# A change to a kernel

A Trainium2 kernel in Tile for eight cores. Each change is traced through the code before it is run; then its result is given, and at the end why.

## The inputs

From the reference program:

~~~python
kernel_name = 'mk_xattn_seq_d1_seqx_r4_00811d'
~~~

The reference program's inputs, by name, type and shape, before any split over the cores:

~~~text
x: bfloat16 [4, 512, 256]
ctx_1024: bfloat16 [4, 512, 256]
L0_xattn_ln_q_g: bfloat16 [256]
L0_xattn_ln_q_b: bfloat16 [256]
L0_xattn_ln_k_g: bfloat16 [256]
L0_xattn_ln_k_b: bfloat16 [256]
L0_xattn_ln_v_g: bfloat16 [256]
L0_xattn_ln_v_b: bfloat16 [256]
L0_xattn_w_q: bfloat16 [256, 256]
L0_xattn_w_k: bfloat16 [256, 256]
L0_xattn_w_v: bfloat16 [256, 256]
L0_xattn_w_fc: bfloat16 [256, 256]
L0_xattn_b_fc: bfloat16 [256]
~~~

## The kernel

This version passes the check below.

~~~python
from contextlib import ExitStack
from concourse import bass, mybir
from concourse.libnrt import (
    PhysicalAddress,
    get_dma_mask_from_physical,
    logical_to_physical_core_id,
)
from concourse.masks import make_identity
ACT = mybir.ActivationFunctionType
ALU = mybir.AluOpType
AX = mybir.AxisListType
BF = mybir.dt.bfloat16
F32 = mybir.dt.float32
ENG = mybir.EngineType
EPS = 1e-5
def input_shard_spec():
    return {
        "x": (("core_a", "core_b"), "hbm", None),
        "ctx_1024": (("core_a", "core_b"), None, None),
    }
def kernel(tc, ins, outs):
    nc = tc.nc
    out = outs[0]
    P = "L0_xattn_"
    xf = ins["x"][:].rearrange("b s d -> (b s) d").rearrange("(t p) d -> p t d", t=2)
    cf = ins["ctx_1024"][:].rearrange("b s d -> (b s) d").rearrange("(t p) d -> p t d", t=4)
    ov = out[:].rearrange("b s d -> (b s) d").rearrange("(r t p) d -> t p r d", r=8, t=2)
    with (
        tc.sbuf_pool(name="sb", bufs=1) as sb,
        tc.tile_pool(name="pp", bufs=16) as pp,
        tc.psum_pool(name="psA", bufs=2) as psA,
        tc.psum_pool(name="psM", bufs=2) as psM,
        tc.manual_schedule(engines={ENG.PE, ENG.Activation, ENG.DVE, ENG.Pool}),
    ):
        stack = ExitStack()
        gath = [sb.tile([128, 8, 256], BF, name=f"gath{t}") for t in range(2)]
        cc_cm = tc.collective(replica_groups=[list(range(8))], shared_outs=[g[:] for g in gath], sems=4)
        xx = sb.tile([128, 2, 256], BF, name="xx")
        cx = [sb.tile([128, 2, 256], BF, name=f"cx{t}") for t in range(2)]
        W = {n: sb.tile([128, 2, 256], BF, name=n) for n in ("w_q", "w_k", "w_v", "w_fc")}
        NG = 5
        gbq = sb.tile([4, 128], BF, name="gbq")
        gbk = sb.tile([2, 128], BF, name="gbk")
        gbv = sb.tile([4, 128], BF, name="gbv")
        bfc = sb.tile([128, 256], BF, name="bfc")
        def wload(n):
            nc.sync.dma_start(out=W[n][:], in_=ins[P + n][:].rearrange("(t p) d -> p t d", p=128))
        nc.sync.dma_start(out=xx[:], in_=xf)
        nc.sync.dma_start(out=cx[0][:], in_=cf[:, 0:2, :])
        wload("w_q")
        wload("w_k")
        nc.sync.dma_start(out=cx[1][:], in_=cf[:, 2:4, :])
        nc.scalar.preload_act_table_set("natural_log_exp_and_others")
        warm = sb.tile([128, 512], BF, name="warm")
        nc.vector.memset(warm[:], 0.0)
        eps = sb.tile([128, 2], F32, name="eps")
        nc.vector.memset(eps[:, 0:1], EPS)
        nc.vector.memset(eps[:, 1:2], -0.5)
        WT = {}
        for n in ("w_q", "w_k"):
            WT[n] = sb.tile([128, 2, 4, 4, 32], BF, name=n + "T")
            nc.vector.memset(WT[n][:], 0.0)
        for n in ("w_v", "w_fc"):
            WT[n] = sb.tile([128, 2, 256], BF, name=n + "T")
        vaug = [sb.tile([128, 16, 17], BF, name=f"vaug{t}") for t in range(4)]
        for t in range(4):
            nc.vector.memset(vaug[t][:, :, 16:17], 1.0)
        ident = sb.tile([128, 128], BF, name="ident")
        GQ, BQ, GK, GV, BV = range(NG)
        gnames = ("ln_q_g", "ln_q_b", "ln_k_g", "ln_v_g", "ln_v_b")
        gdst = (gbq[0:2, :], gbq[2:4, :], gbk[:], gbv[0:2, :], gbv[2:4, :])
        def gload(i):
            nc.gpsimd.dma_start(out=gdst[i], in_=ins[P + gnames[i]][:].rearrange("(t p) -> t p", p=128))
        for i in range(3):
            gload(i)
        make_identity(nc, ident[:])
        gload(3)
        for n in ("w_v", "w_fc"):
            nc.gpsimd.dma_start(out=W[n][:], in_=ins[P + n][:].rearrange("(t p) d -> p t d", p=128))
        psH_cm = tc.psum_pool(name="psH", bufs=1)
        psH = psH_cm.__enter__()
        wps = psH.tile([128, 512], F32, tag="wps", name="wps")
        def keep_warm(n, wps):
            for z in range(n):
                nc.tensor.matmul(wps[:], warm[:, 0:128], warm[:], start=True, stop=True)
        for z in range(42):
            nc.tensor.matmul(wps[:, 0:8], warm[:, 0:128], warm[:, 0:8], start=True, stop=True)
        keep_warm(3, wps)
        nc.tensor.matmul(wps[:, 0:224], warm[:, 0:128], warm[:, 0:224], start=True, stop=True)
        order = [("x", 0), ("c", 0), ("x", 1), ("c", 1), ("c", 2), ("c", 3)]
        idx = {k: i for i, k in enumerate(order)}
        src = {("x", t): xx[:, t, :] for t in range(2)} | {("c", t): cx[t // 2][:, t % 2, :] for t in range(4)}
        nrm = {k: sb.tile([128, 256], BF, name=f"nrm{k[0]}{k[1]}") for k in order}
        st = sb.tile([128, 6, 6], F32, name="st")
        mv = sb.tile([128, 6, 2], F32, name="mv")
        ve = sb.tile([128, 6], F32, name="ve")
        rstd = sb.tile([128, 6], F32, name="rstd")
        def bn(k):
            nc.vector.bn_stats(out=st[:, idx[k], :], in_=src[k])
        def aggr(k):
            nc.vector.bn_aggr(out=mv[:, idx[k], :], in_=st[:, idx[k], :])
        def rs_act(k):
            i = idx[k]
            nc.scalar.activation(ve[:, i : i + 1], mv[:, i, 1:2], ACT.Ln, bias=eps[:, 0:1])
            nc.scalar.activation(rstd[:, i : i + 1], ve[:, i : i + 1], ACT.Exp, scale=-0.5)
        def rs(k):
            i = idx[k]
            nc.gpsimd.tensor_tensor(out=ve[:, i : i + 1], in0=mv[:, i, 1:2], in1=eps[:, 0:1], op=ALU.add)
            nc.gpsimd.tensor_tensor(out=rstd[:, i : i + 1], in0=ve[:, i : i + 1], in1=eps[:, 1:2], op=ALU.pow)
        def norm(k):
            i = idx[k]
            nc.vector.tensor_scalar(
                out=nrm[k][:], in0=src[k], scalar1=mv[:, i, 0:1], scalar2=rstd[:, i : i + 1],
                op0=ALU.subtract, op1=ALU.mult,
            )
        def transp(dst, k):
            for hf in range(2):
                nc.tensor.transpose(dst[:, hf, :], nrm[k][:, hf * 128 : (hf + 1) * 128], ident[:])
        def wtransp(dst, n):
            for hf in range(2):
                for t in range(2):
                    nc.tensor.transpose(
                        dst[:, hf, t * 128 : (t + 1) * 128], W[n][:, t, hf * 128 : (hf + 1) * 128], ident[:]
                    )
        xqT = [sb.tile([128, 2, 128], BF, name=f"xqT{t}") for t in range(2)]
        cT = [sb.tile([128, 2, 128], BF, name=f"cT{t}") for t in range(4)]
        QT = [sb.tile([128, 4, 128], BF, name=f"QT{t}") for t in range(2)]
        KTall = sb.tile([128, 4, 4, 128], BF, name="KT")
        KT = [KTall[:, t] for t in range(4)]
        gsc = sb.tile([128, 2 * NG], F32, name="gsc")
        gsb = sb.tile([128, 2], BF, name="gsb")
        def g(i, hf):
            return gsc[:, 2 * i + hf : 2 * i + hf + 1]
        def proj(dst, wt, rhs):
            for gg in range(4):
                for hf in range(2):
                    nc.tensor.matmul(
                        dst[:, gg, :], wt[:, hf, gg].rearrange("p i c -> p (i c)"), rhs[:, hf, :],
                        start=(hf == 0), stop=(hf == 1),
                    )
        vps, cps, kps = {}, {}, {}
        def v_pe(t):
            vps[t] = psM.tile([128, 256], F32, tag="m", name="vp")
            for hf in range(2):
                nc.tensor.matmul(vps[t][:], cT[t][:, hf, :], WT["w_v"][:, hf, :], start=(hf == 0), stop=(hf == 1))
        def v_out(t):
            nc.vector.tensor_copy(vaug[t][:, :, 0:16], vps[t][:].rearrange("p (h d) -> p h d", h=16))
        def c_pe(t):
            cps[t] = psM.tile([128, 2, 128], BF, tag="m", name="cp")
            transp(cps[t], ("c", t))
        def c_out(t):
            nc.vector.tensor_copy(cT[t][:], cps[t][:])
        def k_pe(t):
            kps[t] = psM.tile([128, 4, 128], F32, tag="m", name="kp")
            proj(kps[t], WT["w_k"], cT[t])
        def k_out(t):
            nc.vector.tensor_copy(KT[t], kps[t][:])
        def xaff(eng, t, xp, hf):
            if eng is nc.scalar:
                eng.activation(xqT[t][:, hf, :], xp, ACT.Identity, bias=g(BQ, hf), scale=g(GQ, hf))
            else:
                eng.tensor_scalar(
                    out=xqT[t][:, hf, :], in0=xp, scalar1=g(GQ, hf), scalar2=g(BQ, hf),
                    op0=ALU.mult, op1=ALU.add,
                )
        pad = "p (g i c) -> p g i c"
        gps = psM.tile([128, 4], BF, tag="m", name="gps")
        nc.tensor.transpose(gps[:], gbq[:], ident[0:4, 0:4])
        wqp = psH.tile([128, 2, 256], BF, name="wqp")
        wkp = [psH.tile([128, 256], BF, name=f"wkp{hf}") for hf in range(2)]
        xp0 = [psA.tile([128, 128], BF, tag="av", name=f"xp{hf}") for hf in range(2)]
        def wk_pe(hf):
            for t in range(2):
                nc.tensor.transpose(
                    wkp[hf][:, t * 128 : (t + 1) * 128], W["w_k"][:, t, hf * 128 : (hf + 1) * 128], ident[:]
                )
        bn(("x", 0))
        aggr(("x", 0))
        rs_act(("x", 0))
        bn(("c", 0))
        aggr(("c", 0))
        rs_act(("c", 0))
        nc.vector.tensor_copy(gsc[:, 0:4], gps[:])
        wtransp(wqp, "w_q")
        wk_pe(0)
        norm(("x", 0))
        nc.scalar.copy(
            WT["w_q"][:, :, :, :, 1:17], wqp[:].rearrange("p t (g i c) -> p t g i c", g=4, i=4)
        )
        bn(("x", 1))
        for hf in range(2):
            nc.tensor.transpose(xp0[hf][:], nrm[("x", 0)][:, hf * 128 : (hf + 1) * 128], ident[:])
        norm(("c", 0))
        aggr(("x", 1))
        rs(("x", 1))
        gload(4)
        wk_pe(1)
        gpk = psM.tile([128, 2], BF, tag="m", name="gpk")
        nc.tensor.transpose(gpk[:], gbk[:], ident[0:2, 0:2])
        cp = psM.tile([128, 2, 128], BF, tag="m", name="cp")
        transp(cp, ("c", 0))
        xaff(nc.vector, 0, xp0[0][:], 0)
        xaff(nc.scalar, 0, xp0[1][:], 1)
        nc.vector.tensor_copy(gsc[:, 4:6], gpk[:])
        nc.vector.tensor_scalar(
            out=WT["w_k"][:, 0, :, :, 1:17], in0=wkp[0][:].rearrange(pad, g=4, i=4),
            scalar1=g(GK, 0), scalar2=None, op0=ALU.mult,
        )
        nc.scalar.activation(
            WT["w_k"][:, 1, :, :, 1:17], wkp[1][:].rearrange(pad, g=4, i=4), ACT.Copy, scale=g(GK, 1)
        )
        nc.vector.tensor_copy(cT[0][:], cp[:])
        qp = psA.tile([128, 4, 128], F32, tag="av", name="qp")
        proj(qp, WT["w_q"], xqT[0])
        nc.scalar.copy(QT[0][:], qp[:])
        bn(("c", 1))
        norm(("x", 1))
        aggr(("c", 1))
        rs(("c", 1))
        kpa = psA.tile([128, 2, 128], F32, tag="av", name="kpa")
        kpb = psH.tile([128, 2, 128], F32, tag="wps", name="kpb")
        for gg in range(4):
            for hf in range(2):
                nc.tensor.matmul(
                    (kpa, kpb)[gg // 2][:, gg % 2, :], WT["w_k"][:, hf, gg].rearrange("p i c -> p (i c)"),
                    cT[0][:, hf, :], start=(hf == 0), stop=(hf == 1),
                )
        nc.vector.tensor_copy(KT[0][:, 0:2], kpa[:])
        nc.scalar.copy(KT[0][:, 2:4], kpb[:])
        xp1 = [psM.tile([128, 128], BF, tag="m", name=f"xq{hf}") for hf in range(2)]
        for hf in range(2):
            nc.tensor.transpose(xp1[hf][:], nrm[("x", 1)][:, hf * 128 : (hf + 1) * 128], ident[:])
        psH_cm.__exit__(None, None, None)
        psS = stack.enter_context(tc.psum_pool(name="psS", bufs=2))
        chunks = []
        for kt in range(2):
            for q in range(2):
                for ip in range(2):
                    chunks.append((q, 0, 128, ip, [0, 1, 2, 3], [kt]))
        for gp in range(2):
            for ip in range(2):
                chunks.append((0, 0, 128, ip, [2 * gp, 2 * gp + 1], [2, 3]))
        for gp in range(2):
            for ip in range(2):
                chunks.append((1, 0, 128, ip, [2 * gp, 2 * gp + 1], [2, 3]))
        NC = len(chunks)
        sps, pts = {}, {}
        def fill_bank(n):
            if av[0] is None:
                av_bank(0)
            for z in range(n):
                nc.tensor.matmul(bank[0][:], warm[:, 0:128], warm[:], start=True, stop=True, skip_group_check=True)
        busy = (10, 12, 14, 15)
        def score(n, sp=None):
            q, q0, qn, ip, gs, kts = chunks[n]
            if sp is None:
                sp = psS.tile([128, 2, 512], F32, tag="s", name="sp")
            j = 0
            for kt in kts:
                for gg in gs:
                    for b in range(2):
                        i = 2 * ip + b
                        rows = slice(32 * i, 32 * i + 32)
                        nc.tensor.matmul(
                            sp[:, b, j * qn : (j + 1) * qn], KT[kt][rows, gg, :], QT[q][rows, gg, q0 : q0 + qn],
                            start=True, stop=True, tile_position=(32 * i, 0),
                        )
                    for b in range(2 if n in busy else 0):
                        i = 2 - 2 * ip + b
                        rows = slice(32 * i, 32 * i + 32)
                        nc.tensor.matmul(
                            spare[b][:, 0:200], warm[rows, 0:128], warm[rows, 0:200],
                            start=False, stop=True, tile_position=(32 * i, 0), skip_group_check=True,
                        )
                    j += 1
            return sp
        def expo(n, sp=None):
            q, q0, qn, ip, gs, kts = chunks[n]
            sp = sp or sps[n]
            w = len(gs) * len(kts) * qn
            pt = pp.tile([128, 2, 512], BF, tag="pt", name="pt")
            nc.scalar.activation(pt[:, :, 0:w], sp[:, :, 0:w], ACT.Exp, scale=0.25)
            pts[n] = pt
        av, spare, bank = [None, None], [None, None], [None, None]
        def av_bank(q):
            bank[q] = psA.tile([128, 512], F32, tag="av", name="av")
            av[q] = bank[q][:, 0:272].rearrange("p (h d) -> p h d", d=17)
            spare[q] = bank[q][:, 272:512]
        def fill(q, n=1):
            for z in range(n):
                nc.tensor.matmul(
                    spare[q][:, 32:240], warm[:, 0:128], warm[:, 32:240],
                    start=False, stop=True, skip_group_check=True,
                )
        late = [None]
        def late_bank():
            late[0] = psS.tile([128, 2, 512], F32, tag="s", name="late")[:, 0, 0:136].rearrange("p (h d) -> p h d", d=17)
        def attv(n, groups=range(4)):
            q, q0, qn, ip, gs, kts = chunks[n]
            first = n == 2 * q
            if av[q] is None:
                av_bank(q)
            j = 0
            for kt in kts:
                for gg in gs:
                    for b in range(2 if gg in groups else 0):
                        h = 4 * gg + 2 * ip + b
                        dst = late[0][:, h - 8, :] if q and gg >= 2 else av[q][:, h, :]
                        nc.tensor.matmul(
                            dst, pts[n][:, b, j * qn : (j + 1) * qn], vaug[kt][:, h, :],
                            start=first, stop=(kt == 3), skip_group_check=True,
                        )
                        first = False
                    j += 1
        vb = sb.tile([128, 2], F32, name="vb")
        res = sb.tile([128, 256], F32, name="res")
        rec, cs, ct, fot = {}, {}, {}, {}
        pieces = [(0, 0, 128), (1, 0, 128)]
        for z in range(2):
            rec[z] = sb.tile([128, 16, 1], F32, name=f"rec{z}")
            cs[z] = sb.tile([128, 16, 16], BF, name=f"cs{z}")
            ct[z] = [sb.tile([128, 128], BF, name=f"ct{z}{c}") for c in range(2)]
        def normalise(z, lo, hi, acc=None):
            hs = slice(lo, hi)
            acc = av[z][:, hs] if acc is None else acc
            nc.vector.reciprocal(rec[z][:, hs, :], acc[:, :, 16:17])
            nc.vector.tensor_tensor(
                out=cs[z][:, hs, :], in0=acc[:, :, 0:16], in1=rec[z][:, hs, :].to_broadcast([128, hi - lo, 16]),
                op=ALU.mult,
            )
        def fc_t(z, c, eng=None):
            q, q0, qn = pieces[z]
            r = slice(q0, q0 + qn)
            ctp = psM.tile([128, 128], BF, tag="m", name="ctp")
            nc.tensor.transpose(
                ctp[:, 0:qn], cs[z][r].rearrange("p h d -> p (h d)")[:, c * 128 : (c + 1) * 128], ident[r, r]
            )
            if eng is nc.scalar:
                eng.activation(ct[z][c][:], ctp[:], ACT.Identity, bias=vb[:, c : c + 1])
            else:
                nc.vector.tensor_scalar(
                    out=ct[z][c][:], in0=ctp[:], scalar1=vb[:, c : c + 1], scalar2=None, op0=ALU.add
                )
        def fc_m(z, c):
            q, q0, qn = pieces[z]
            r = slice(q0, q0 + qn)
            if c == 0:
                fot[z] = psM.tile([128, 256], F32, tag="m", name="fo")
            if c == 0 and z:
                for k, t in enumerate((xx[:, 1, :], bfc[:])):
                    nc.tensor.matmul(fot[z][:], ident[:], t, start=(k == 0), stop=False)
            nc.tensor.matmul(
                fot[z][r, :], ct[z][c][:, 0:qn], WT["w_fc"][:, c, :], start=(c == 0 and not z), stop=(c == 1),
                **({} if qn == 128 else {"tile_position": (0, q0)}),
            )
        def add(z):
            q, q0, qn = pieces[z]
            r = slice(q0, q0 + qn)
            if z:
                nc.vector.tensor_copy(gath[1][:, 0, 0:144], fot[z][:, 0:144])
                nc.scalar.copy(gath[1][:, 0, 144:256], fot[z][:, 144:256])
            else:
                nc.vector.tensor_tensor(out=gath[0][:, 0, :], in0=fot[z][:], in1=res[:], op=ALU.add)
        parts = [[(0, 128)], [(0, 64), (64, 128)]]
        def send(z):
            for arm in tc.SwitchCoreId([ENG.Pool, ENG.SP], n=512):
                rank = arm.logical % 8
                dst_l = arm.logical - rank
                src_p = int(arm) % 128
                dst_p = logical_to_physical_core_id(dst_l, arm.node_id_4, trn_type="TRN2")
                pa = PhysicalAddress.from_phys(dst_p, node_id=arm.node_id_4)
                if not rank:
                    cc.wait_entry_barrier(synchronizes=[])
                for k, (a, b) in enumerate(parts[z]):
                    sem = cc.sems[z + k]
                    if rank:
                        mask = get_dma_mask_from_physical(src_p, dst_p)
                        cc.remote_dma(
                            gath[z][a:b, rank, :], gath[z][a:b, 0, :], remote_sem=sem,
                            pid=pa.pnc, routing_id=pa.rid, dma_engine_mask=mask, local_sem=cc.sems[3],
                        )
                    else:
                        n = 0
                        for rr in range(1, 8):
                            sp_ = logical_to_physical_core_id(dst_l + rr, arm.node_id_4, trn_type="TRN2")
                            n += bin(get_dma_mask_from_physical(sp_, dst_p)).count("1")
                        cc.wait_inc(sem, n, acquire=[gath[z][a:b]])
                        nc.sync.dma_start(out=ov[z][a:b], in_=gath[z][a:b])
                if rank and z:
                    cc.wait_inc(
                        cc.sems[3], 3 * bin(mask).count("1"),
                        acquire_for_writing=[gath[0][:, 0, :], gath[1][:, 0, :]], block_collective=True,
                    )
        LIMIT = 300.0
        blk = sb.tile([128, 4], BF, name="blk")
        ones = sb.tile([128, 1], BF, name="ones")
        sq = [sb.tile([128, 4, 128], BF, name=f"sq{j}") for j in range(6)]
        nmax = sb.tile([128, 1], F32, name="nmax")
        over = sb.tile([128, 1], BF, name="over")
        flag = sb.tile([1, 1], mybir.dt.int32, name="flag")
        def square(j, eng=None):
            t = (QT[0][:], QT[1][:], *KT)[j]
            (eng or nc.gpsimd).tensor_tensor(out=sq[j][:], in0=t, in1=t, op=ALU.mult)
        def sqmax(j, k):
            nc.vector.tensor_tensor(out=sq[j][:], in0=sq[j][:], in1=sq[k][:], op=ALU.max)
        def sqnorms():
            nps = psM.tile([128, 32], F32, tag="m", name="nps")
            for c, j in enumerate((0, 2)):
                for gg in range(4):
                    nc.tensor.matmul(
                        nps[:, 16 * c + 4 * gg : 16 * c + 4 * gg + 4], sq[j][:, gg, :], blk[:], start=True, stop=True
                    )
            nc.vector.tensor_reduce(out=nmax[:], in_=nps[:], axis=AX.X, op=ALU.max)
            nc.vector.tensor_scalar(out=over[:], in0=nmax[:], scalar1=LIMIT, scalar2=None, op0=ALU.is_gt)
        def raise_flag():
            bp = psM.tile([1, 1], F32, tag="m", name="bp")
            nc.tensor.matmul(bp[:], over[:], ones[:], start=True, stop=True)
            nc.vector.tensor_scalar(out=flag[:], in0=bp[:], scalar1=0.5, scalar2=None, op0=ALU.is_gt)
        def shift_rows_and_redo():
            e0 = sb.tile([128, 1], F32, name="e0")
            idv = ident[:].rearrange("p (i c) -> p i c", c=32)
            e1 = sb.tile([128, 2], F32, name="e1")
            for z, c in enumerate((0, 17)):
                nc.vector.tensor_reduce(out=e1[:, z : z + 1], in_=idv[:, :, c], axis=AX.X, op=ALU.add)
            nc.vector.tensor_tensor(out=e0[:], in0=e1[:, 0:1], in1=e1[:, 1:2], op=ALU.add)
            mx = sb.tile([128, 2, 4, 4], F32, name="mx")
            qg = [sb.tile([128, 128], BF, name=f"qg{q}") for q in range(2)]
            kg = sb.tile([128, 4, 128], BF, name="kg")
            def group(gd):
                for q in range(2):
                    nc.scalar.copy(qg[q][:], QT[q][:, gd, :].rearrange("p o k -> p (o k)"))
                nc.scalar.copy(kg[:], KTall[:, :, gd, :].rearrange("p t o k -> p t (o k)"))
            with tc.For_i(0, 4) as gi:
                gd = bass.ds(gi, 1)
                group(gd)
                for q in range(2):
                    for i in range(4):
                        rows = slice(32 * i, 32 * i + 32)
                        ps = psM.tile([128, 4, 128], F32, tag="m", name="smax")
                        nc.tensor.matmul(
                            ps[:], qg[q][rows, :], kg[rows],
                            start=True, stop=True, tile_position=(32 * i, 0),
                        )
                        nc.vector.tensor_reduce(out=mx[:, q, i, gd], in_=ps[:], axis=AX.XY, op=ALU.max)
            for q in range(2):
                hi = sb.tile([128, 4, 4], BF, name=f"hi{q}")
                mxp = sb.tile([128, 4, 4, 32], BF, name=f"mxp{q}")
                nc.gpsimd.memset(mxp[:], 0.0)
                nc.vector.tensor_scalar(out=hi[:], in0=mx[:, q], scalar1=-1.0, scalar2=None, op0=ALU.mult)
                nc.vector.tensor_copy(mxp[:, :, :, 0], hi[:].rearrange("p i g -> p g i"))
                nc.vector.scalar_tensor_tensor(
                    out=mxp[:, :, :, 17], in0=mx[:, q].rearrange("p i g -> p g i"), scalar=-1.0,
                    in1=hi[:].rearrange("p i g -> p g i"), op0=ALU.mult, op1=ALU.subtract,
                )
                ps = psM.tile([128, 4, 128], BF, tag="m", name="smt")
                for gg in range(4):
                    nc.tensor.transpose(ps[:, gg, :], mxp[:, gg].rearrange("p i c -> p (i c)"), ident[:])
                nc.vector.tensor_tensor(out=QT[q][:], in0=QT[q][:], in1=ps[:], op=ALU.add)
            nc.vector.tensor_scalar(out=KTall[:], in0=KTall[:], scalar1=e0[:], scalar2=None, op0=ALU.add)
            for q in range(2):
                nc.tensor.matmul(
                    av[q].rearrange("p h d -> p (h d)"), warm[:, 0:128], warm[:, 0:272],
                    start=True, stop=True, skip_group_check=True,
                )
            with tc.For_i(0, 4) as gi:
                gd = bass.ds(gi, 1)
                group(gd)
                for ip in range(2):
                    for q in range(2):
                        sp = sps[NC - 1]
                        for kt in range(4):
                            for b in range(2):
                                i = 2 * ip + b
                                rows = slice(32 * i, 32 * i + 32)
                                nc.tensor.matmul(
                                    sp[:, b, kt * 128 : (kt + 1) * 128],
                                    kg[rows, kt, :], qg[q][rows, :],
                                    start=True, stop=True, tile_position=(32 * i, 0),
                                )
                        pt = pp.tile([128, 2, 512], BF, tag="pt", name="pt")
                        nc.scalar.activation(pt[:], sp[:], ACT.Exp, scale=0.25)
                        for kt in range(4):
                            for b in range(2):
                                i = 2 * ip + b
                                nc.tensor.matmul(
                                    av[q].rearrange("p (g i) d -> p g i d", i=4)[:, gd, i, :].rearrange("p o d -> p (o d)"),
                                    pt[:, b, kt * 128 : (kt + 1) * 128],
                                    vaug[kt][:].rearrange("p (g i) d -> p g i d", i=4)[:, gd, i, :].rearrange("p o d -> p (o d)"),
                                    start=False, stop=True, skip_group_check=True,
                                )
            for q in range(2):
                normalise(q, 0, 16)
            fc_t(0, 0, nc.scalar)
            fc_t(0, 1, nc.scalar)
            fc_m(0, 0)
            fc_m(0, 1)
            add(0)
            fc_t(1, 0, nc.scalar)
        def S(n):
            sps[n] = score(n)
        def w_pe(n, b):
            for hf in range(2):
                for t in range(2):
                    nc.tensor.matmul(
                        bank[b][:, hf * 256 + t * 128 : hf * 256 + t * 128 + 128],
                        W[n][:, t, hf * 128 : (hf + 1) * 128], ident[:],
                        start=(hf + t == 0), stop=True, skip_group_check=True,
                    )
        def wv_out(hf):
            nc.vector.tensor_scalar(
                out=WT["w_v"][:, hf, :], in0=bank[1][:, hf * 256 : hf * 256 + 256],
                scalar1=g(GV, hf), scalar2=None, op0=ALU.mult,
            )
        S(0)
        S(1)
        xaff(nc.vector, 1, xp1[0][:], 0)
        xaff(nc.scalar, 1, xp1[1][:], 1)
        expo(0)
        square(0)
        bn(("c", 2))
        norm(("c", 1))
        aggr(("c", 2))
        rs(("c", 2))
        bn(("c", 3))
        qp1 = psM.tile([128, 4, 128], F32, tag="m", name="qp1")
        proj(qp1, WT["w_q"], xqT[1])
        c_pe(1)
        fill_bank(1)
        for z in range(10):
            nc.tensor.matmul(bank[0][:, 0:8], warm[:, 0:128], warm[:, 0:8], start=True, stop=True, skip_group_check=True)
        w_pe("w_fc", 0)
        av_bank(1)
        nc.tensor.matmul(bank[1][:, 0:4], gbv[:], ident[0:4, 0:4], start=True, stop=True, skip_group_check=True)
        nc.vector.tensor_copy(QT[1][:], qp1[:])
        expo(1)
        aggr(("c", 3))
        rs(("c", 3))
        c_out(1)
        nc.vector.tensor_copy(gsc[:, 6:10], bank[1][:, 0:4])
        nc.gpsimd.tensor_copy(gsb[:], gsc[:, 2 * BV : 2 * BV + 2])
        S(2)
        k_pe(1)
        S(3)
        expo(2)
        nc.vector.memset(ones[:], 1.0)
        nc.vector.tensor_reduce(
            out=blk[:], in_=ident[:].rearrange("p (i c) -> p i c", c=32), axis=AX.X, op=ALU.max
        )
        norm(("c", 2))
        square(1, nc.vector)
        c_pe(2)
        w_pe("w_v", 1)
        k_out(1)
        square(2)
        square(3)
        norm(("c", 3))
        c_out(2)
        S(4)
        expo(3)
        c_pe(3)
        wv_out(0)
        c_out(3)
        wv_out(1)
        nc.vector.tensor_copy(WT["w_fc"][:], bank[0][:].rearrange("p (h d) -> p h d", h=2))
        S(5)
        k_pe(2)
        k_out(2)
        square(4)
        expo(4)
        S(6)
        k_pe(3)
        sqmax(0, 1)
        k_out(3)
        expo(5)
        S(7)
        v_pe(0)
        v_out(0)
        square(5, nc.vector)
        cc = cc_cm.__enter__()
        nc.gpsimd.dma_start(out=bfc[:], in_=ins[P + "b_fc"][:].unsqueeze(0).to_broadcast([128, 256]))
        nc.gpsimd.tensor_tensor(out=res[:], in0=xx[:, 0, :], in1=bfc[:], op=ALU.add)
        expo(6)
        S(8)
        v_pe(1)
        v_out(1)
        wvr = sb.tile([128, 2, 256], BF, name="wvr")
        nc.vector.tensor_copy(wvr[:], bank[1][:].rearrange("p (h d) -> p h d", h=2))
        attv(0)
        expo(7)
        S(9)
        attv(1)
        attv(4)
        expo(8)
        S(10)
        sqmax(2, 3)
        sqmax(4, 5)
        sqmax(2, 4)
        v_pe(2)
        v_out(2)
        attv(5)
        expo(9)
        S(11)
        v_pe(3)
        v_out(3)
        sqnorms()
        expo(10)
        S(12)
        attv(8)
        expo(11)
        S(13)
        raise_flag()
        attv(9)
        attv(10)
        expo(12)
        S(14)
        attv(11)
        normalise(0, 0, 16)
        lo, hi = (0, 1), (2, 3)
        attv(2, lo)
        attv(3, lo)
        vbp = psM.tile([128, 2], F32, tag="m", name="vbp")
        for c in range(2):
            for hf in range(2):
                nc.tensor.matmul(
                    vbp[:, c : c + 1], wvr[:, hf, c * 128 : (c + 1) * 128], gsb[:, hf : hf + 1],
                    start=(hf == 0), stop=(hf == 1),
                )
        nc.vector.tensor_copy(vb[:], vbp[:])
        expo(13)
        unsafe = nc.values_load(
            flag[0:1, 0:1], engines=[ENG.PE, ENG.Activation, ENG.DVE, ENG.Pool, ENG.SP], min_val=0, max_val=1,
            skip_runtime_bounds_check_because="is_gt writes 0 or 1",
        )
        S(15)
        attv(6, lo)
        attv(7, lo)
        fc_t(0, 0)
        fc_t(0, 1)
        expo(14)
        attv(12)
        attv(13)
        normalise(1, 0, 8)
        late_bank()
        attv(2, hi)
        fc_m(0, 0)
        fc_m(0, 1)
        add(0)
        for n in (3, 6, 7):
            attv(n, hi)
        expo(15)
        attv(14)
        attv(15)
        fc_t(1, 0, nc.scalar)
        normalise(1, 8, 16, late[0])
        def finish():
            send(0)
            fc_m(1, 0)
            fc_t(1, 1)
            fc_m(1, 1)
            add(1)
            send(1)
        with tc.If(unsafe != 0, preferred_fallthrough_block=False) as cond:
            shift_rows_and_redo()
            finish()
        with cond.Else():
            cc.rebase()
            finish()
        cc_cm.__exit__(None, None, None)
        stack.close()
~~~

## The check

Each version is built for the chip and then run in the instruction-level simulator with its race detector on. The run must end, and the outputs must be finite and agree with the reference within bounds. A version can fail by a data race, a semaphore race, a deadlock, NaN or inf, wrong values, a read of memory that it has not written, or a refusal by the build. The simulator fills memory that was never written with NaN and refuses most reads of bytes that still belong to an earlier tile. Tile gives a tile its slot at its first write; tiles of one tag take their slots in the order in which the code first writes them, while other ready work may be reordered; a deadlock over slots is found when the kernel is built.

## Change 1, to the kernel above

~~~diff
--- before.py
+++ after.py
@@ -269,7 +269,7 @@
                         i = 2 - 2 * ip + b
                         rows = slice(32 * i, 32 * i + 32)
                         nc.tensor.matmul(
-                            spare[b][:, 0:200], warm[rows, 0:128], warm[rows, 0:200],
+                            spare[1 if n > 13 else b][:, 0:200], warm[rows, 0:128], warm[rows, 0:200],
                             start=False, stop=True, tile_position=(32 * i, 0), skip_group_check=True,
                         )
                     j += 1
@@ -344,11 +344,8 @@
         def fc_m(z, c):
             q, q0, qn = pieces[z]
             r = slice(q0, q0 + qn)
-            if c == 0:
+            if c == 0 and not z:
                 fot[z] = psM.tile([128, 256], F32, tag="m", name="fo")
-            if c == 0 and z:
-                for k, t in enumerate((xx[:, 1, :], bfc[:])):
-                    nc.tensor.matmul(fot[z][:], ident[:], t, start=(k == 0), stop=False)
             nc.tensor.matmul(
                 fot[z][r, :], ct[z][c][:, 0:qn], WT["w_fc"][:, c, :], start=(c == 0 and not z), stop=(c == 1),
                 **({} if qn == 128 else {"tile_position": (0, q0)}),
@@ -357,8 +354,8 @@
             q, q0, qn = pieces[z]
             r = slice(q0, q0 + qn)
             if z:
-                nc.vector.tensor_copy(gath[1][:, 0, 0:144], fot[z][:, 0:144])
-                nc.scalar.copy(gath[1][:, 0, 144:256], fot[z][:, 144:256])
+                nc.vector.tensor_copy(gath[1][:, 0, 0:128], fot[z][:, 0:128])
+                nc.scalar.copy(gath[1][:, 0, 128:256], fot[z][:, 128:256])
             else:
                 nc.vector.tensor_tensor(out=gath[0][:, 0, :], in0=fot[z][:], in1=res[:], op=ALU.add)
         parts = [[(0, 128)], [(0, 64), (64, 128)]]
@@ -654,8 +651,11 @@
         normalise(1, 8, 16, late[0])
         def finish():
             send(0)
+            fot[1] = psM.tile([128, 256], F32, tag="m", name="fo")
+            for k, t in enumerate((xx[:, 1, :], bfc[:])):
+                nc.tensor.matmul(fot[1][:], ident[:], t, start=(k == 0), stop=False)
+            fc_t(1, 1)
             fc_m(1, 0)
-            fc_t(1, 1)
             fc_m(1, 1)
             add(1)
             send(1)
~~~

### Trace

1. The diff, hunk by hunk.
 - Hunk 1, in `score`: the filler matmuls of chunks 14 and 15 take `spare[1]` for both `b`. Touches the PSUM banks `bank[0]` and `bank[1]` (tag `av`, pool `psA`), columns 272 to 471.
 - Hunk 2, in `fc_m`: allocation of `fot[1]` and the two seed matmuls with `ident` are removed. Touches tag `m` of `psM`, 2 slots.
 - Hunk 3, in `add`: the split of `gath[1]` between DVE and ACT moves from column 144 to 128.
 - Hunk 4, in `finish`: `fot[1]` is allocated and seeded there, and `fc_t(1, 1)` precedes `fc_m(1, 0)`.

2. Hunk 1, which chunks. `busy = (10, 12, 14, 15)`. Chunks 0 to 7 come from the first loop, 8 to 11 are q=0 and 12 to 15 are q=1, in the order (gp, ip). So 10 is gp=1, ip=0; 12 is gp=0, ip=0; 14 is gp=1, ip=0; 15 is gp=1, ip=1. The condition `n > 13` holds for 14 and 15 only; chunks 10 and 12 keep `spare[b]`.

3. Does `spare[1]` exist by then? `av_bank(1)` runs before `S(2)` and sets `bank[1]`, `av[1]` and `spare[1] = bank[1][:, 272:512]`. The slice 0:200 fits within 240 columns. The name and the bytes are there.

4. Are the values in bank 1 harmed? `warm` is all zeros, and the filler has `start=False`. It adds zero or overwrites with zero in columns 272 to 471, which `av[1]` (columns 0 to 271) does not use. The earlier w_v data in these columns left through `wvr`, whose `tensor_copy` is written after `S(8)`, before `S(14)`. For q=1 the `start=True` matmul is the first of `attv(2, lo)`, issued after `S(14)`; it clears bits of the bank, and `S(15)` then writes zeros where bits are clear. No accumulated column is touched. The numbers survive, if each write lands.

5. Do the writes land, given the row tiles? Trace chunk 14: ip=0, gs=[2,3], kts=[2,3], so four (kt, gg) trips.
 - Trip 1 (kt=2, gg=2): scores with i=0 go to `sp[:, 0, 0:128]` at tile position (0, 0), and i=1 go to `sp[:, 1, 0:128]` at (32, 0). `sp` is [128, 2, 512] fp32, so each `b` is its own 2 KiB bank.
 - The filler then has `i = 2 - 2 * ip + b`: b=0 gives i=2, rows 64 to 95, position (64, 0), output `spare[1][:, 0:200]`; b=1 gives i=3, rows 96 to 127, position (96, 0), output the same `spare[1][:, 0:200]`.
 - Trips 2 and 3 repeat these positions with j=1 and 2, and trip 4 ends with j=3.
 So adjacent PE instructions from row tiles 64 and 96 write the same bank, the same 128 partitions and the same 200 columns. Before the change b=0 went to `bank[0]` and b=1 to `bank[1]`, one row tile per bank.

6. Does anything order the two? Both are on the PE queue, and different row groups run concurrently: the Trainium skill (TensorE: Matmul & The Clock Gate) gives starts about 4 ns apart for packed row tiles, while 200 columns take about 83 ns at 2.4 GHz. Nearly the whole streams overlap. No instruction using the full array stands between b=0 and b=1 of one trip; the next instruction after them is the next trip's score at row tile 0. No semaphore can help either, since both are on one engine and the kernel writes none between them. Queue order is issue order here and does not keep the two streams out of the bank together.

7. Is such an overlap a fault? The Trainium skill (PSUM — Partial Sum Buffer) states that different row tiles may not access the same PSUM bank at the same time, that software must keep them apart, and that two TensorE writes from different row tiles into one bank × quadrant raised `PSUM_COLLISION` at 4 or more fp32 columns per matmul. The output here covers 200 columns in all four quadrants. Tile's bank tracking serializes two different engines; two TensorE instructions get queue order only, which the language describes as insufficient across row tiles. `skip_group_check=True` concerns accumulation groups and orders nothing. This is a bank conflict on every schedule.

8. Chunk 15, for completeness: ip=1, fillers have i=0 and i=1, positions (0, 0) and (32, 0), again both into `bank[1]`. The same conflict comes four more times. Between 14 and 15 stand full 128-row matmuls (`attv(11)`, K=128), which share every row group, so the pair across chunks is not the problem.

9. Hunk 2 and 4, accumulation on `fot[1]`. The seeds are `start=(k == 0)`, then `fc_m(1, 0)` has `start=(c == 0 and not z)` = False and `stop=False`, `fc_m(1, 1)` has stop True. The transpose of `fc_t(1, 1)` falls between, but into `ctp`, another slot and so another bank. Its bit clearing stays in that bank. The sum is unchanged: x, bias, two products.

10. Slots of tag `m`, 2 buffers. First writes run ctp(0,0), ctp(0,1), fo0, ctp(1,0), fo1, ctp(1,1). After the change the seed writes `fot[1]` first and ctp(1,1) next, the same sequence. fo1 needs ctp(0,1) and fo0's turn over: fo0 is read by `add(0)`, already issued; ctp(1,1) needs ctp(1,0), read by the ACT activation of `fc_t(1, 0, nc.scalar)`, issued earlier. No cycle over slots. Each arm of the If calls `finish()` and makes its own tile.

11. Readiness of `fc_t(1, 1)`: it reads `cs[1]` heads 8 to 15, written by `normalise(1, 8, 16, late[0])` before `finish` (or by the redo's `normalise`). `vb` is written before `expo(13)`. `fc_m(1, 0)` reads `ct[1][0]`, from `fc_t(1, 0)`. `xx` and `bfc` were loaded long before.

12. Hunk 3: columns 0:128 and 128:256 cover 256 without gap or overlap. Both engines read one fp32 bank of `fot[1]`; Tile serializes that pair of different engines. `send(1)` reads both halves of `gath[1]` afterwards as tracked accesses.

13. Weighing. Hunks 2 to 4 keep the sums, slots and readers in order. The one fault is hunk 1: row tiles 64 and 96 (then 0 and 32) write `bank[1]` at once, certain at the first trip of `S(14)`. It adds zeros, so wrong values would be secondary; the residual doubt is whether the simulator's race detector models concurrent row tiles. The forecast is a PSUM bank conflict.

Verdict before the run: it fails with a data race (chance of passing: 24 in 100).

### Result

The version failed with a data race.

~~~text
concourse.bass_interp.WorkerRaceCondition: Worker process crashed during simulation: 1 (exit code 1), 2 (exit code 1), 3 (exit code 1), 4 (exit code 1), 5 (exit code 1), 6 (exit code 1), 7 (exit code 1), 8 (exit code 1)
Worker 1 raised bass_rust.PsumBankConflict: PSUM bank conflict (core 0): PE WRITE(av_386) and the earlier PE WRITE(av_386) both use PSUM bank 1, partitions 0-31, and nothing orders them: the earlier instruction is PE instruction #608 and engine PE is only synchronized with PE instructions through #604. PSUM collision: two Tensor Engine matmuls from different row tiles (stationary operands at SBUF partitions 96 and 64, tiling mode 32x128) write the same PSUM bank quadrant (partitions 0-127 and 0-127) without ordering. The PE array runs different row tiles of one tiling mode concurrently; on trn [cut]
Prior Instruction I-653 :  PE Matmult out=[dt.float32@av_386_set+272:[[512, 128], [1, 200]]] in=[dt.bfloat16@warm_127_set+49152:[[512, 32], [1, 200]], dt.bfloat16@warm_127_set+49152:[[512, 32], [1, 128]]] start_tensor_calc=False stop_tensor_calc=True tile_size=(32, 128) tile_position=(96, 0) ldweights=False  layer=timed_kernel
Current Instruction I-697 :  PE Matmult out=[dt.float32@av_386_set+272:[[512, 128], [1, 200]]] in=[dt.bfloat16@warm_127_set+32768:[[512, 32], [1, 200]], dt.bfloat16@warm_127_set+32768:[[512, 32], [1, 128]]] start_tensor_calc=False stop_tensor_calc=True tile_size=(32, 128) tile_position=(64, 0) ldweights=False  layer=timed_kernel
Prior Instruction Traceback:
File "kernel.py", line 604, in kernel
S(12)
File "kernel.py", line 497, in S
sps[n] = score(n)
File "kernel.py", line 271, in score
nc.tensor.matmul(
~~~

## Trying a fix

Steps 5 to 7 name the line, but the reported pair spans two chunks, which step 8 dismissed. The earlier write, traced to `S(12)`, is its b=1 filler at row tile 96 into `spare[1]`; the current one, at row tile 64 and likely from `S(14)` since its traceback is cut, is the b=0 filler that `spare[1 if n > 13 else b]` moved there. PE is synchronized only through #604, short of #608, so the `attv` calls between do not order them. A repair must keep unordered row tiles out of one bank. With `spare[b]`, rows 64 stay in bank 0 and rows 96 in bank 1 for chunks 10, 12 and 14. Chunk 15 changes to rows 0 and 32, but its b=0 write waits for `normalise(0, 0, 16)`, which reads bank 0 after `attv(11)`, hence after chunk 14. Sparing bank 0 in chunk 15 would lose that order.

~~~diff
--- before.py
+++ after.py
@@ -270,5 +270,5 @@
                         rows = slice(32 * i, 32 * i + 32)
                         nc.tensor.matmul(
-                            spare[1 if n > 13 else b][:, 0:200], warm[rows, 0:128], warm[rows, 0:200],
+                            spare[b][:, 0:200], warm[rows, 0:128], warm[rows, 0:200],
                             start=False, stop=True, tile_position=(32 * i, 0), skip_group_check=True,
                         )
~~~

Every filler again has the bank and ordering of the passing kernel. The early seeds of `fot[1]`, the earlier `fc_t(1, 1)` and the split at 128 remain. The first writes of tag `m` keep their order, fo1 then the last ctp, and each slot's former readers are issued earlier; the transpose clears bits only in its own bank. A second fault in `finish` could have been hidden by the early stop, but none shows in the slots, sums or columns. Chance of passing: 93 in 100.

The patched version passed the check.

The pass confirms that restoring `spare[b]` cures the fault; the patched version was not run on a chip. It gives up hunk 1, so chunk 15 again waits for `normalise(0, 0, 16)`. Hunks 2 to 4 passed together, none tested alone. Naming `S(14)` was an inference over left-out lines of the traceback; by the printed code only chunk 14 puts row tile 64 into bank 1. "which step 8 dismissed" is false: step 8 weighed chunk 14 against 15, not 12 against 14.

## Why change 1 failed

The rule is in the message and in the Trainium skill (PSUM — Partial Sum Buffer): different row tiles of one tiling mode that write one bank quadrant need ordering, and PE queue order is not enough.

In the passing kernel bank 1 got row tile 96 in chunks 10, 12 and 14, and row tile 32 only in chunk 15. That change of row tile was ordered through the other bank, because the b=0 filler precedes the b=1 filler on PE and had to wait for a DVE read that itself follows chunk 14.

Adjacent b=0 and b=1 fillers in chunk 14 of the failing version would also meet on a chip, at far more than the 4 columns from which the page measured the error.

The trace in hindsight. The forecast of a failure by PSUM bank conflict was right. Steps 5 to 7 decided it: fillers of different row tiles share `bank[1]` and nothing orders them.

Step 13 misplaces the first meeting, "row tiles 64 and 96 (then 0 and 32) write `bank[1]` at once": the run stopped one filler earlier, at row tile 96 of chunk 12 against 64 of chunk 14. Step 8's reason also fails: full-height matmuls into the other bank, such as `attv(9)` and `attv(10)`, stood between 12 and 14 and did not order that pair for the detector. Step 6's "No semaphore can help either" is false as well: the message counts how far PE is synchronized with its own instructions, so a wait that follows the earlier filler's completion would order the two.

The doubt whether the detector models row tiles is settled: it does. The pair inside chunk 14 was never reached in the failing run. The patched version bears out steps 9 to 12, which held hunks 2 to 4 to be sound.

To carry over. When a row-tiled filler matmul is redirected to another PSUM bank, list every write to that bank in issue order, earlier calls included, and check that any two writes to one of its quadrants from different row tiles of one tiling mode are ordered by something other than the PE queue. Check too whether the old bank supplied a wait that the new one does not.
